# A change to a kernel

A Trainium2 kernel in raw Bass. Each change is traced through the code before it is run; then its result is given, and at the end why.

## The inputs

The reference program's inputs, by name, type and shape:

~~~text
L0_attn_x: float32 [2, 2048, 256]
L0_attn_Wq_w: float32 [256, 256]
L0_attn_Wq_b: float32 [256]
L0_attn_Wk_w: float32 [256, 256]
L0_attn_Wk_b: float32 [256]
L0_attn_Wv_w: float32 [256, 256]
L0_attn_Wv_b: float32 [256]
L0_attn_convq_w: float32 [256, 256, 3]
L0_attn_convq_b: float32 [256]
L0_attn_convk_w: float32 [256, 256, 3]
L0_attn_convk_b: float32 [256]
L0_attn_qproj_w: float32 [256, 512]
L0_attn_qproj_b: float32 [256]
L0_attn_kproj_w: float32 [256, 512]
L0_attn_kproj_b: float32 [256]
L0_attn_tau1_w: float32 [512, 1, 3]
L0_attn_tau1_b: float32 [512]
L0_attn_tau2_w: float32 [16, 512, 1]
L0_attn_tau2_b: float32 [16]
L0_attn_del1_w: float32 [512, 1, 3]
L0_attn_del1_b: float32 [512]
L0_attn_del2_w: float32 [16, 512, 1]
L0_attn_del2_b: float32 [16]
L0_attn_out_w: float32 [256, 256]
L0_attn_out_b: float32 [256]
L0_ffn_weight: float32 [256, 256]
L0_ffn_bias: float32 [256]
L0_ffn_delta_w: float32 [256, 8]
L0_ffn_delta_act: float32 [1]
~~~

## The kernel

This version passes the check below. Parts that the changes do not touch are left out, as marked.

~~~python
from contextlib import ExitStack
import concourse.bass as bass
from concourse import mybir
F32 = mybir.dt.float32
I32 = mybir.dt.int32
F32R = mybir.dt.float32r
BF16 = mybir.dt.bfloat16
ALU = mybir.AluOpType
ACT = mybir.ActivationFunctionType
AX = mybir.AxisListType
P = 128
NB, L, D = 2, 2048, 256
H, DK = 16, 16
CT = D // P
TAPS = 3
LP = L + TAPS - 1
CH = 512
NQ = L // CH
NCHUNK = NB * NQ
TT = CH // P
HG = 4
NG = NB * H // HG
NIT = NG * NQ
KT = L // P
HALF = P // 2
HH = HG // 2
K_PARTS = (0, 0, 1)
Q_PARTS = (0, 1, 0)
TERMS = len(K_PARTS)
ROW_AUG = TERMS * DK
ROW_MAX = ROW_AUG + 2
K_S = ROW_MAX
K_ST = ROW_MAX + 2
VW = DK + 1
ZW = 64
BLOCK = 32
NBLK = D // BLOCK
EPS = 1e-5
TINY = 1e-30
LN2 = 0.6931471805599453
ROOT_START = float(0x5F3759DF)
NEWTON = 3
EXPONENT = 0x7F800000
THREE = ((0, 0), (0, 1), (1, 0))
GROUP_DMAS = 2 * (2 * TERMS + 1)
def chain(eng, sem, base=0):
    count = [0]
    def link(instruction):
        count[0] += 1
        instruction.then_inc(sem, 1)
        eng.wait_ge(sem, base + count[0])
    link.count = count
    return link
def high(eng, part, x):
    return eng.tensor_copy(part, x)
def low(eng, part, x, high_part):
    return eng.tensor_tensor(part, x, high_part.bitcast(F32), ALU.subtract)
def quantise(nc, link, v, x, n, work, scratch, small, factor):
# ... lines 59 to 61 left out
    link(nc.vector.tensor_reduce(p2, blocks(x), AX.X, ALU.max, apply_absolute_value=True))
# ... lines 63 to 76 left out
def layer_kernel(nc, t, out):
    dram = lambda name, shape, dt: nc.dram_tensor(name, shape, dt, kind="Internal").ap()
    k_parts = dram("k_parts", [2, NB, H, DK, L], F32)
    q_parts = dram("q_parts", [2, NB, H, DK, L], F32)
    delta_parts = dram("delta_parts", [2, NB, H, L], F32)
# ... lines 82 to 85 left out
    with ExitStack() as top:
        def sb(ctx, name, shape, dt=F32):
            return ctx.enter_context(nc.sbuf_tensor(name, shape, dt))
        def sem(name):
            return top.enter_context(nc.semaphore(name))
        ps = top.enter_context(nc.psum_tensor("ps", [P, 8, CH], F32))
        k_set = sb(top, "k_set", [P, 2, HH, L], F32R)
        q_set = sb(top, "q_set", [P, 2, HH, L], F32R)
        v_all = sb(top, "v_all", [P, NB * KT, H, VW])
        ident_f = sb(top, "ident_f", [P, P])
        bv_bc = sb(top, "bv_bc", [P, D])
# ... lines 97 to 100 left out
        dve_chain = sem("dve_chain")
        def group_load(eng, g, done, cols=slice(0, L)):
            b, h0 = g // (H // HG), g % (H // HG) * HG
            for n in range(GROUP_DMAS):
                half, r = n // (GROUP_DMAS // 2), n % (GROUP_DMAS // 2)
                heads = slice(h0 + HH * half, h0 + HH * (half + 1))
                base = HALF * half
                if r < 2 * TERMS:
                    dst, src, parts = (k_set, k_parts, K_PARTS) if r < TERMS else (q_set, q_parts, Q_PARTS)
                    r %= TERMS
                    eng.dma_start(dst[base + DK * r:base + DK * (r + 1), g % 2, :, cols].bitcast(F32),
                                  src[parts[r], b, heads, :, cols].rearrange("h d l -> d h l")).then_inc(done, 16)
                else:
                    eng.dma_start(k_set[base + ROW_AUG:base + ROW_AUG + 2, g % 2, :, cols].bitcast(F32),
                                  delta_parts[:, b, heads, cols]).then_inc(done, 16)
        loads_of = lambda groups: 16 * GROUP_DMAS * (NQ + groups - 1)
        UNITS = HH * TT * NQ
        LEAD = 12
        DEFER = 3
        W_AT, FT_AT = (22, 0), (25, UNITS // 2)
        O_AT = {(28 + n, 8 * a + 5): ("o", n, a) for n in range(3) for a in range(TT)}
        items = []
        for j in range(NIT):
            for u in range(UNITS):
                items.append((j, u))
                if u == DEFER - 1 and j > 0:
                    items.append((j - 1, "rows"))
                if (j, u) == FT_AT:
                    items.append((j, "ft"))
                if (j, u) in O_AT:
                    items.append((j, O_AT[j, u]))
        items.append((NIT - 1, "rows"))
        rows_at = {j: s for s, (j, u) in enumerate(items) if u == "rows"}
        o_at = {u[1:]: s for s, (j, u) in enumerate(items) if (j, u) in [(k[0], v) for k, v in O_AT.items()]}
        PER = UNITS + 1
        SLOTS = 2 * KT
        s_bank = lambda s: 4 + 2 * (s % 2)
        warm_exp = sb(top, "warm_exp", [P, 1])
        nm = sb(top, "nm", [P, HG * TT])
        nm_pad = sb(top, "nm_pad", [P, P], F32R)
        nm_parts = nm_pad[:, 0:2 * HG * TT].rearrange("p (h t q) -> p h t q", h=HG, t=2)
        nm_rows = sb(top, "nm_rows", [2 * HG * TT, P], F32R)
        nm_max, nm_high, pad_zero, rows_set = sem("nm_max"), sem("nm_high"), sem("pad_zero"), sem("rows_set")
        ROWS_INC = 16 * HG
        mx = sb(top, "mx", [P, 2, 2, HH, TT, NQ])
        s_full, s_free = sem("s_full"), sem("s_free")
        nm_ready, group_loaded = sem("nm_ready"), sem("group_loaded")
        def rows_of(half, count):
            return slice(HALF * half, HALF * half + count)
        def place_of(j, u):
            if j == 0:
                return u % (HH * TT) // HH, u % HH, u // (HH * TT)
            return u // (HH * NQ), u // NQ % HH, u % NQ
        def s_unit(pe, s):
            j, u = items[s]
            if s >= 2:
                pe.wait_ge(s_free, s - 1)
            g, lo = j // NQ, j % NQ * CH
            qt, jh, kc = place_of(j, u)
            if j == 0 and (qt, jh) == (0, 0):
                pe.wait_ge(group_loaded, 16 * GROUP_DMAS * (kc + 1))
            if u == 0 and j % NQ == 0 and j > 0:
                pe.wait_ge(group_loaded, loads_of(g + 1))
            for half in range(2):
                r = rows_of(half, K_S)
                last = nc.tensor.matmul(ps[:, s_bank(s) + half, :], q_set[r, g % 2, jh, lo + qt * P:lo + (qt + 1) * P],
                                        k_set[r, g % 2, jh, kc * CH:(kc + 1) * CH], start=True, stop=True)
            last.then_inc(s_full, 1)
        def max_unit(dve, s):
            j, u = items[s]
            dve.wait_ge(s_full, s + 1)
            qt, jh, kc = place_of(j, u)
            b0 = s_bank(s)
            nc.vector.tensor_reduce(mx[:, j % 2, :, jh, qt, kc], ps[:, b0:b0 + 2, :], AX.X, ALU.max).then_inc(s_free, 1)
        def rows_turn(pe, s):
            j, u = items[s]
            pe.wait_ge(s_free, s - 1)
            pe.wait_ge(nm_ready, j + 1)
            nc.tensor.transpose(ps[:, s_bank(s), 0:P], nm_pad[:].bitcast(F32), ident_f[:]).then_inc(s_full, 1)
        def rows_copy(dve, s):
            j, u = items[s]
            dve.wait_ge(s_full, s + 1)
            if j > 0:
                dve.wait_ge(rows_set, j * ROWS_INC)
            nc.vector.tensor_copy(nm_rows[:], ps[0:2 * HG * TT, s_bank(s), 0:P]).then_inc(s_free, 1)
        def row_maxima(dve, s):
            j, u = items[s]
            dve.wait_ge(s_free, s + 1)
            if j > 0:
                dve.wait_ge(nm_ready, j)
            nc.vector.tensor_reduce(nm[:], mx[:, j % 2].rearrange("p a j q c -> p (a j q) c"), AX.X, ALU.max, negate=True).then_inc(nm_max, 1)
        def split_max(pool, j):
            pool.wait_ge(nm_max, j + 1)
            if j > 0:
                pool.wait_ge(s_full, rows_at[j - 1] + 1)
            cols = nm[:].rearrange("p (h q) -> p h q", h=HG)
            high(nc.gpsimd, nm_parts[:, :, 0], cols).then_inc(nm_high, 1)
            pool.wait_ge(nm_high, j + 1)
            low(nc.gpsimd, nm_parts[:, :, 1], cols, nm_parts[:, :, 0]).then_inc(nm_ready, 1)
        def rows_store(sp, j):
            sp.wait_ge(s_free, rows_at[j] + 1)
            g, lo = j // NQ, j % NQ * CH
            for h in range(HG):
                row = HALF * (h // HH) + ROW_MAX
                sp.dma_start(q_set[row:row + 2, g % 2, h % HH, lo:lo + CH].bitcast(F32).rearrange("t (a l) -> t a l", a=TT),
                             nm_rows[h * 2 * TT:(h + 1) * 2 * TT, :].bitcast(F32)).then_inc(rows_set, 16)
        early = top.enter_context(ExitStack())
        q_sp = sb(early, "q_sp", [P, CT, 2, CH], F32R)
        k_sp = sb(early, "k_sp", [P, CT, 2, CH], F32R)
# ... lines 210 to 229 left out
        W_CONV, W_PROJ = 2 * CT * TAPS * D, 2 * 2 * CT * D
# ... lines 231 to 251 left out
        N_DW = 8
        v_bank = lambda n, v: 5 if (n, v) == (0, 1) else 2
        TD_BANK = 3
        COMBOS = [(k, c, r) for c in range(CT) for r in range(2) for k in range(2)]
        ONE_EACH = lambda *places: [int(p in places) for p in range(15)]
        PRE_STEP = {2: ONE_EACH(6, 9, 10, 13, 14)} | {n: ONE_EACH(5, 6, 9, 10, 13, 14) for n in range(3, 7)} | {7: [1] * 13 + [0, 0]}
        DVE_PLACES = ((0, 1, 2), (3, 4, 5), (6,), (7, 8, 9), (10,), (11, 12, 13), (14,))
# ... lines 259 to 271 left out
        def x_load(eng, n):
            b, lo = n // NQ, n % NQ * CH
            eng.dma_start(x_c[:, n % 2], t["x_t"][:, :, b, lo:lo + CH + TAPS - 1].rearrange("c p l -> p c l")).then_inc(x_loaded[n % 2], 16)
        with nc.Block() as block:
            @block.sync
            def _(sp):
                def store_parts(dst, src, n, o, done):
                    b, lo = n // NQ, n % NQ * CH
                    sp.dma_start(dst[:, b, 2 * HG * o:2 * HG * (o + 1), :, lo:lo + CH].rearrange("t h d l -> (h d) t l"),
                                 src[:, o].bitcast(F32)).then_inc(done, 16)
                for s in (1, 0):
                    side = "qk"[s]
                    sp.dma_start(proj[:, s, CT:], t[f"proj{side}"].rearrange("(a p) o -> p a o", p=P)[:, CT:]).then_inc(w_loaded[s], 16)
                    sp.dma_start(conv[:, s], t[f"conv{side}"].rearrange("(a p) t c -> p a t c", p=P)).then_inc(w_loaded[s], 16)
                    sp.dma_start(proj[:, s, :CT], t[f"proj{side}"].rearrange("(a p) o -> p a o", p=P)[:, :CT]).then_inc(w_in_loaded, 16)
                    sp.dma_start(w_in[:, s], t[f"w{side}"].rearrange("(a p) i -> p a i", p=P)).then_inc(w_in_loaded, 16)
                sp.dma_start(biases[:], t["biases"]).then_inc(w_in_loaded, 16)
                x_load(sp, 0)
                sp.dma_start(wv_t[:], t["wv"].rearrange("(a p) o -> p a o", p=P)).then_inc(wv_loaded, 16)
                sp.dma_start(bv_bc[:], t["bv"].partition_broadcast(P)).then_inc(wv_loaded, 16)
                x_load(sp, 1)
                for n in range(NCHUNK):
                    b, lo = n // NQ, n % NQ * CH
                    if n + 2 < NCHUNK:
                        sp.wait_ge(conv_done, 8 * n + 8)
                        sp.wait_ge(x_ready, n + 1)
                        x_load(sp, n + 2)
                    sp.wait_ge(td_ready, n + 1)
                    sp.dma_start(tau_rows[b, :, lo:lo + CH], td[0:H, :]).then_inc(tau_stored, 16)
                    sp.wait_ge(tau_stored, 16 * (n + 1))
                    if n > 0:
                        sp.wait_ge(q_evac, CT * n)
                    for o in range(CT):
                        src = tau_rows[b, 2 * HG * o:2 * HG * (o + 1), lo:lo + CH].unsqueeze(1).broadcast_to([2 * HG, DK, CH])
                        sp.dma_start(tau_r[:, o], src).then_inc(tau_loaded, 16)
                    if 0 < n <= NQ:
                        sp.wait_ge(k_stored, 16 * CT * n)
                        sp.wait_ge(q_stored, 16 * CT * n)
                        sp.wait_ge(d_stored, 16 * n)
                        if n > 1:
                            sp.wait_ge(group_loaded, 16 * GROUP_DMAS * (n - 1))
                        group_load(sp, 0, group_loaded, slice((n - 1) * CH, n * CH))
                    for o in range(CT):
                        sp.wait_ge(k_split, CT * n + o + 1)
                        store_parts(k_parts, k_sp, n, o, k_stored)
                    if n == NCHUNK - 1:
                        rows_store(sp, 0)
                    sp.wait_ge(d_split, n + 1)
                    sp.dma_start(delta_parts[:, b, :, lo:lo + CH].rearrange("t h l -> h t l"), d_sp[32:32 + H].bitcast(F32)).then_inc(d_stored, 16)
                    for o in range(CT):
                        sp.wait_ge(q_split, CT * n + o + 1)
                        store_parts(q_parts, q_sp, n, o, q_stored)
            @block.gpsimd
            def _(pool):
                nc.gpsimd.memset(ident_f[:], 0.0).then_inc(ident_ready, 1)
                nc.gpsimd.memset(eps_col[:], EPS).then_inc(ident_ready, 1)
                nc.gpsimd.memset(nm_pad[:].bitcast(F32), 0.0).then_inc(pad_zero, 1)
                pool.wait_ge(ident_ready, 2)
                nc.gpsimd.affine_select(out=ident_f[:], in_=ident_f[:], compare_op=ALU.not_equal, fill=1.0, base=0,
                                        pattern=[[-1, P]], channel_multiplier=1).then_inc(ident_ready, 1)
                def split_low(n):
                    pool.wait_ge(x_high, n + 1)
                    low(nc.gpsimd, x_p[:, n % 2, 1], x_c[:, n % 2], x_p[:, n % 2, 0]).then_inc(x_ready, 1)
                    pool.wait_ge(x_ready, n + 1)
                for n, ones in enumerate((k_set[:].bitcast(F32), q_set[:].bitcast(F32), v_all[:, :, :, DK:VW])):
                    if n == 2:
                        split_low(0)
                        pool.wait_ge(beta_full, 2)
                    nc.gpsimd.memset(ones, 1.0).then_inc(ones_set, 1)
                    pool.wait_ge(ones_set, n + 1)
                pool.wait_ge(pad_zero, 1)
                for n in range(NCHUNK):
                    if n + 1 < NCHUNK:
                        split_low(n + 1)
                    if n == NCHUNK - 1:
                        split_max(pool, 0)
                        pool.wait_ge(nm_ready, 1)
                    pool.wait_ge(d_high, n + 1)
                    low(nc.gpsimd, d_sp[32:32 + H, 1], td[32:32 + H], d_sp[32:32 + H, 0]).then_inc(d_split, 1)
                    pool.wait_ge(d_split, n + 1)
                    for o in range(CT):
                        pool.wait_ge(q_high, CT * n + o + 1)
                        low(nc.gpsimd, q_sp[:, o, 1], qx[:, o], q_sp[:, o, 0]).then_inc(q_split, 1)
                        pool.wait_ge(q_split, CT * n + o + 1)
            @block.scalar
            def _(act):
# ... lines 358 to 370 left out
                def split_high(n):
                    act.wait_ge(x_loaded[n % 2], 16 * (n // 2 + 1))
                    if n >= 2:
                        act.wait_ge(q_full, CT * (n - 1))
                    nc.scalar.activation(x_p[:, n % 2, 0], x_c[:, n % 2], ACT.Copy).then_inc(x_high, 1)
# ... lines 376 to 381 left out
                def gelu(n):
                    for j, (k, c, r) in enumerate(COMBOS):
                        act.wait_ge(conv_done, 8 * n + j + 1)
                        nc.scalar.activation(hid[:, k, c, r], hid[:, k, c, r], ACT.Gelu).then_inc(gelu_done, 1)
# ... lines 386 to 428 left out
            def _(dve):
# ... lines 430 to 508 left out
                def pre_max(n, place):
                    for s in (s for p in DVE_PLACES[place] for s in pre_at.get((n, p), ())):
                        j, u = items[s]
                        if u == "rows":
                            rows_copy(dve, s)
                            continue
                        max_unit(dve, s)
                        if u == UNITS - 1:
                            row_maxima(dve, s)
                for n in range(NCHUNK):
                    more = n + 1 < NCHUNK
                    if more:
# ... lines 521 to 546 left out
            def _(pe):
# ... lines 548 to 565 left out
                def beta(s, order):
                    for o in range(CT):
                        cols = slice(P * o, P * (o + 1))
                        for k in range(TAPS):
                            group = [(d_t[:, s, c, k, cols], b_in[:, s, c:c + 1]) for c in range(CT)]
                            if k == 1:
                                group += [(proj[:, s, CT + m, cols], b_conv[:, s, m:m + 1]) for m in range(CT)]
                            for n, (w, v) in enumerate(group):
                                last = nc.tensor.matmul(ps[:, 6 + order, o * 3 + k:o * 3 + k + 1], w, v, start=(n == 0), stop=(n == len(group) - 1))
                    last.then_inc(beta_full, 1)
                def project(n, side, o, done, place):
                    terms = [(c, tap, k) for c in range(CT) for tap in range(TAPS) for k in THREE]
                    for m, (c, tap, (kw, kx_)) in enumerate(terms):
                        mm = nc.tensor.matmul(ps[:, o, :], m_p[:, kw, side, c, tap, P * o:P * (o + 1)], x_p[:, n % 2, kx_, c, tap:tap + CH],
                                              start=(m == 0), stop=(m == len(terms) - 1))
                        if m == len(terms) - 1:
                            mm.then_inc(done, 1)
                        if m % 6 == 5:
                            pre_scores(n, place + m // 6)
# ... lines 585 to 601 left out
                    last.then_inc(td_full, 1)
                def pre_scores(n, place):
                    for s in pre_at.get((n, place), ()):
                        if items[s][1] == "rows":
                            rows_turn(pe, s)
                        else:
                            s_unit(pe, s)
                beta(1, 0)
                pe.wait_ge(m_out, 2 * TAPS)
                for n in range(NCHUNK):
# ... lines 612 to 650 left out
        CD = TT * D
# ... lines 652 to 657 left out
        A_INC = 16 * (HG + CT)
        Z_SETS = ((0, NQ), (NQ, NQ + 2), (NQ + 2, NQ + 3), (NQ + 3, NCHUNK))
        z_set_of = lambda n: next(k for k, (lo, hi) in enumerate(Z_SETS) if lo <= n < hi)
        def z_load(sp, k):
            for n in range(*Z_SETS[k]):
                sp.dma_start(z[:, n], z_rows[n].rearrange("g h (s e) -> (g h s) e", e=ZW)).then_inc(z_loaded[k], 16)
        def z_reciprocal(dve, k):
            lo, hi = Z_SETS[k]
            dve.wait_ge(z_loaded[k], 16 * (hi - lo))
            nc.vector.reciprocal(rz[:, lo:hi], z[:, lo:hi]).then_inc(z_ready, 1)
        def z_store(sp, k):
            sp.wait_ge(z_ready, k + 1)
            for n in range(*Z_SETS[k]):
                sp.dma_start(rz_rows[n].rearrange("g h (s e) -> (g h s) e", e=ZW), rz[:, n]).then_inc(z_stored[k], 16)
# ... lines 672 to 683 left out
        with ExitStack() as s3:
# ... lines 685 to 691 left out
            EARLY, BY_DVE = 3, 5
# ... lines 693 to 715 left out
            AHEAD = 2
            E_BUFS = 4
            ST_BUFS = 3
# ... lines 719 to 724 left out
            st_full = sem("st_full")
# ... lines 726 to 731 left out
            TILES = KT * HG
            Z_AT = NIT // NB
            LAST = (NIT - 1) * KT
            PROJECT_AT = {x0 + a: (n, a) for n, x0 in ((3, LAST - 3), (4, LAST + 1), (5, LAST + 10)) for a in range(TT)}
            PVW = CH // 2
            st_bank = lambda n: 1 + n % ST_BUFS
            with nc.Block() as block:
                @block.tensor
                def _(pe):
                    def block_of(dst, p, a):
                        nc.tensor.matmul(dst, ones3[:], bias3[:, 0, 0, :], start=True, stop=False)
                        nc.tensor.matmul(dst, ident_f[:], x_in[:, p, a, :], start=False, stop=False)
# ... lines 744 to 746 left out
                    def loaded(n):
                        pe.wait_ge(x_in_loaded[n % 2], 16 * (n // 2 + 1))
                        pe.wait_ge(a_norm, n + 1)
                    def unread(bank, pairs):
                        for m in range(pairs):
                            for half in range(2):
                                r = rows_of(half, K_S)
                                nc.tensor.matmul(ps[:, bank + half, :], q_set[r, (NG - 1) % 2, 0, 0:P], k_set[r, (NG - 1) % 2, 0, 0:CH], start=True, stop=True)
                    def s_item(s):
                        j, u = items[s]
                        if isinstance(u, tuple):
                            n, a = u[1:]
                            pe.wait_ge(s_free, s - 1)
                            if a == 0:
                                loaded(n)
                            if (n, a) == (0, 0):
                                pe.wait_ge(bias_ready, 1)
                            block_of(ps[:, s_bank(s), 0:D], n % 2, a).then_inc(s_full, 1)
                            return
                        if u == "ft":
                            pe.wait_ge(s_free, s - 1)
                            pe.wait_ge(fq_ready, 1)
                            for c in range(CT):
                                for o in range(CT):
                                    last = nc.tensor.transpose(ps[:, s_bank(s), c * D + o * P:c * D + (o + 1) * P], w_quant[:, o, P * c:P * (c + 1)], ident_f[:])
                            last.then_inc(s_full, 1)
                            return
                        if s == len(items) - 1:
                            pe.wait_ge(s_free, s - 1)
                            unread(s_bank(s), 4)
                        if u == "rows":
                            rows_turn(pe, s)
                        else:
                            s_unit(pe, s)
                    def st(x, jh):
                        i, kt = x // KT, x % KT
                        g, lo = i // NQ, i % NQ * CH
                        if kt == 0 and jh == 0:
                            pe.wait_ge(rows_set, ROWS_INC * (i + 1))
                        for half in range(2):
                            n = HG * x + HH * jh + half
                            if n >= ST_BUFS:
                                pe.wait_ge(e_ready, n - ST_BUFS + 1)
                            r = rows_of(half, K_ST)
                            nc.tensor.matmul(ps[:, st_bank(n), :], k_set[r, g % 2, jh, kt * P:(kt + 1) * P],
                                             q_set[r, g % 2, jh, lo:lo + CH], start=True, stop=True).then_inc(st_full, 1)
                    def pv_half(i, kt, part):
                        x = KT * i + kt
                        if part == 0:
                            if kt == 0 and i > 0:
                                pe.wait_ge(att_evac, i)
                            if i % NQ == 0 and kt % 4 == 0:
                                pe.wait_ge(v_ready, 4 * (i // NQ) + kt // 4 + 1)
                            pe.wait_ge(e_ready, HG * (x + 1))
                        for h in range(HG):
                            last = nc.tensor.matmul(ps[32 * h:32 * (h + 1), 0, PVW * part:PVW * (part + 1)], v_grp[:, kt, h, :],
                                                    e[:, x % E_BUFS, h * CH + PVW * part:h * CH + PVW * (part + 1)],
                                                    start=(kt == 0 and part == 0), stop=(kt == KT - 1 and part == 1), skip_group_check=True)
                        if part == 1:
                            last.then_inc(pv_done, 1)
                    def project(n, a):
                        if a == 0:
                            loaded(n)
                            if n < 5:
                                pe.wait_ge(s_free, len(items))
                            elif n == 5:
                                pe.wait_ge(y_ready, 4)
                            elif n == 7:
                                pe.wait_ge(y_ready, 7)
                        last = block_of(tok(o_bank(n), a), n % 2, a)
                        if a % 2:
                            last.then_inc(o_full, 1)
# ... lines 819 to 854 left out
                            st(x, jh)
                    issued = PRE
                    for i in range(NIT):
                        goal = items.index((i + 2, LEAD)) if i + 2 < NIT else len(items) - 1
                        due = goal - issued
                        slots = SLOTS * 3 // 4 if i == NIT - 2 else SLOTS
                        first = issued
                        for k in range(KT):
                            x = KT * i + k
                            for jh in range(HH):
# ... lines 865 to 867 left out
                                while issued < first + min(due, due * (2 * k + jh + 1) // slots):
                                    s_item(issued)
                                    issued += 1
                                if i == NIT - 2 and 2 * k + jh == slots:
                                    s_item(len(items) - 1)
                            if x in PROJECT_AT:
                                project(*PROJECT_AT[x])
                    for n in range(NCHUNK):
# ... lines 876 to 884 left out
                def _(act):
                    def root_of(k, n):
                        act.wait_ge(mean[k], n + 1 if k else n + 1 - BY_DVE)
                        nc.scalar.activation(std[:, k, n], mv[:, k, n, :, 1], ACT.Sqrt, bias=eps_col[:]).then_inc(root[k], 1)
                    def norm(k, n, bank0, dst, done):
                        act.wait_ge(affine[k], n + 1 if k else n + 1 - BY_DVE)
                        for a in range(TT):
                            last = nc.scalar.activation(dst[:, a], tok(bank0, a), ACT.Identity, scale=rstd[:, k, n, a:a + 1], bias=shift[:, k, n, a:a + 1])
                        last.then_inc(done, 1)
                    def finish(n):
                        if n >= 2:
                            act.wait_ge(out_stored[n % 2], 16 * (n // 2))
                        norm(1, n, f_bank(n), o_sb[:, n % 2], out_ready)
# ... lines 898 to 948 left out
                def _(dve):
                    norm_count = [0, 0]
                    def norm_link(k, instruction):
                        instruction.then_inc(chain_norm[k], 1)
                        norm_count[k] += 1
                        dve.wait_ge(chain_norm[k], norm_count[k])
                    def run_items(first, last):
                        for s in range(first, last):
                            j, u = items[s]
                            if u == "ft":
                                dve.wait_ge(s_full, s + 1)
                                dve.wait_ge(fd_exp, 2)
                                link = chain(dve, chain_fw)
                                link(nc.vector.tensor_scalar(fw[:], ps[:, s_bank(s), :].rearrange("p (i o) -> p i o", i=CT), act_factor[:], 0.25, ALU.mult, ALU.mult))
                                nc.vector.engine_nop().then_inc(s_free, 1)
                                link(high(nc.vector, fw_p[:, 0], fw[:]))
                                low(nc.vector, fw_p[:, 1], fw[:], fw_p[:, 0]).then_inc(fw_ready, 1)
                                continue
                            if u == "rows":
                                rows_copy(dve, s)
                                continue
                            if isinstance(u, tuple):
                                n, a = u[1:]
                                dve.wait_ge(s_full, s + 1)
                                if n == 2:
                                    dve.wait_ge(v_ready, 4 * NG)
                                nc.vector.tensor_copy(y_of[n][:, a], ps[:, s_bank(s), 0:D]).then_inc(s_free, 1)
                                dve.wait_ge(s_free, s + 1)
                                norm_link(0, nc.vector.bn_stats(stats[:, 0, n, a], y_of[n][:, a]))
                                continue
                            if (j, u) == (Z_AT + 3, 0):
                                z_reciprocal(dve, 0)
                            if u == 0 and j >= 2:
                                dve.wait_ge(nm_max, j - 1)
                            max_unit(dve, s)
                            if u == UNITS - 1:
                                row_maxima(dve, s)
                    W_STEP = 6
                    w_first = items.index(W_AT)
                    cursor = [w_first]
# ... lines 989 to 992 left out
                    def link_and_run(instruction):
                        w_link(instruction)
                        run_items(cursor[0], cursor[0] + W_STEP)
                        cursor[0] += W_STEP
# ... lines 997 to 999 left out
                    def pace():
                        upto = min(cursor[0] + pace_step[0], len(items))
                        run_items(cursor[0], upto)
                        cursor[0] = upto
# ... lines 1004 to 1016 left out
                    def gathered(k, n):
                        for a in range(TT):
                            last = nc.vector.bn_aggr(mv[:, k, n, a], stats[:, k, n, a])
                        if k == 1 or n >= BY_DVE:
                            last.then_inc(mean[k], 1)
                        else:
                            norm_link(k, last)
                    def scale_shift(k, n):
                        dve.wait_ge(root[k], n + 1 if k else n + 1 - BY_DVE)
                        norm_link(k, nc.vector.reciprocal(rstd[:, k, n], std[:, k, n]))
                        nc.vector.scalar_tensor_tensor(shift[:, k, n], mv[:, k, n, :, 0], -1.0, rstd[:, k, n], ALU.mult, ALU.mult).then_inc(affine[k], 1)
                    def inverse_roots(lo, hi):
                        var, r, v = std[:, 0, lo:hi], rstd[:, 0, lo:hi], shift[:, 0, lo:hi]
                        def link(instruction):
                            norm_link(0, instruction)
                            pace()
                        link(nc.vector.tensor_scalar(var, mv[:, 0, lo:hi, :, 1], EPS, None, ALU.add))
                        link(nc.vector.tensor_scalar(r.bitcast(I32), var.bitcast(I32), -0.5, ROOT_START, ALU.mult, ALU.add))
                        for _ in range(NEWTON):
                            link(nc.vector.scalar_tensor_tensor(v, r, -0.5, var, ALU.mult, ALU.mult))
                            link(nc.vector.tensor_tensor(v, v, r, ALU.mult))
                            link(nc.vector.scalar_tensor_tensor(r, v, 1.5, r, ALU.add, ALU.mult))
                        link(nc.vector.scalar_tensor_tensor(v, mv[:, 0, lo:hi, :, 0], -1.0, r, ALU.mult, ALU.mult))
# ... lines 1040 to 1043 left out
                    def link(instruction):
                        quant_link(instruction)
                        pace()
                    def scales(n):
                        dve.wait_ge(y_ready, n + 1)
                        link(nc.vector.tensor_reduce(p2, blocks(y_of[n]), AX.X, ALU.max, apply_absolute_value=True))
                        link(nc.vector.tensor_scalar(p2, p2, TINY, None, ALU.max))
                        link(nc.vector.tensor_scalar(p2.bitcast(I32), p2.bitcast(I32), EXPONENT, None, ALU.bitwise_and))
                        link(nc.vector.tensor_scalar(sc, p2, 0.25, act_factor[:], ALU.mult, ALU.mult))
                        link(nc.vector.reciprocal(rs, sc))
                        link(nc.vector.tensor_tensor(blocks(work[:]), blocks(y_of[n]), wide(rs), ALU.mult))
                    def steps(n):
                        link(nc.vector.tensor_scalar(work[:], work[:], 6.0, -6.0, ALU.min, ALU.max))
                        link(nc.vector.tensor_scalar(scr[:].bitcast(I32), work[:].bitcast(I32), EXPONENT, None, ALU.bitwise_and))
                        link(nc.vector.tensor_scalar(scr[:], scr[:], 1.0, 0.75 * 2.0**23, ALU.max, ALU.mult))
                    def lift(n):
                        link(nc.vector.tensor_tensor(work[:], work[:], scr[:], ALU.add))
# ... lines 1061 to 1066 left out
                    def rounds(n):
                        lift(n)
                        settle(n)
                    def normalised(n):
                        for a in range(TT):
                            src = y_of[n][:, a] if n < EARLY else tok(o_bank(n), a)
                            last = nc.vector.tensor_scalar(y_of[n][:, a], src, rstd[:, 0, n, a:a + 1], shift[:, 0, n, a:a + 1], ALU.mult, ALU.add)
                        last.then_inc(y_ready, 1)
# ... lines 1075 to 1085 left out
                    rounds(0)
                    pace_step[0] = 0
                    run_items(cursor[0], len(items))
                    z_reciprocal(dve, 1)
                    gathered(0, 1)
                    gathered(0, 2)
                    inverse_roots(1, EARLY)
                    normalised(1)
                    scales(1)
                    steps(1)
# ... lines 1096 to 1147 left out
                def _(pool):
                    def refill(g, c):
                        b, h0 = g // (H // HG), g % (H // HG) * HG
                        nc.gpsimd.tensor_copy(v_grp[:, 4 * c:4 * (c + 1), :, 0:VW],
                                              v_all[:, b * KT + 4 * c:b * KT + 4 * (c + 1), h0:h0 + HG, :]).then_inc(v_ready, 1)
                    def biases():
                        pool.wait_ge(ffn_loaded, 16 * 4)
                        link = chain(pool, bias_cut)
                        link(nc.gpsimd.memset(bias3[:], 0.0))
                        link(nc.gpsimd.memset(ones3[:], 0.0))
                        link(nc.gpsimd.tensor_copy(ident_b[:], ident_f[:]))
                        for k, row in enumerate((0, 32, 64)):
                            link(nc.gpsimd.memset(ones3[row:row + 1], 1.0))
                            for r in range(2):
                                link(nc.gpsimd.tensor_copy(bias3[row:row + 1, :, r], bias_in[row:row + 1]))
                            if k < 2:
                                link(nc.gpsimd.tensor_copy(cut[:], bias_in[:]))
                                link(nc.gpsimd.tensor_copy(cut_f[:], cut[:]))
                                link(nc.gpsimd.tensor_tensor(bias_in[:], bias_in[:], cut_f[:], ALU.subtract))
                        pool.sem_inc(bias_ready, 1)
                    def normalise(n):
                        p = n % 2
                        pool.wait_ge(a_loaded[p], A_INC * (n // 2 + 1))
                        nc.gpsimd.tensor_tensor(a_t[p], a_t[p], r_t[p], ALU.mult).then_inc(a_norm, 1)
                    nc.gpsimd.memset(v_grp[:], 0.0).then_inc(v_zero, 1)
                    pool.wait_ge(v_zero, 1)
                    for c in range(4):
                        refill(0, c)
                    biases()
                    for i in range(NIT):
                        g = i // NQ
                        if i == Z_AT + 8:
                            normalise(0)
                            normalise(1)
                        if i in (NIT - 4, NIT - 3):
                            normalise(i - (NIT - 4) + 2)
                        for c in range(4):
                            if c == 2 and i + 1 < NIT:
                                split_max(pool, i + 1)
                            if i % NQ == NQ - 1 and i + 1 < NIT:
                                pool.wait_ge(pv_done, KT * i + 4 * (c + 1))
                                refill(g + 1, c)
                    for n in range(4, NCHUNK):
                        normalise(n)
# ... lines 1192 to 1198 left out
                    def out_store(n):
                        sp.wait_ge(out_ready, n + 1)
                        sp.dma_start(out[n * CH:(n + 1) * CH, :].rearrange("(a p) d -> p a d", p=P), o_sb[:, n % 2]).then_inc(out_stored[n % 2], 16)
# ... lines 1202 to 1257 left out
def kernel(**inputs):
# ... lines 1259 to 1281 left out
    t = {k[3:]: nc.dram_tensor(k, v.shape, mybir.dt.from_np(v.dtype), kind="ExternalInput").ap() for k, v in arrays.items()}
    out = nc.dram_tensor("out", (NB * L, D), F32, kind="ExternalOutput").ap()
# ... lines 1284 to 1287 left out
~~~

## The check

Each version is built for the chip and then run in the instruction-level simulator with its race detector on. The run must end, and the outputs must be finite and agree with the reference within bounds. A version can fail by a data race, a semaphore race, a deadlock, NaN or inf, wrong values, a read of memory that it has not written, or a refusal by the build. The simulator fills memory that was never written with NaN and refuses most reads of bytes that still belong to an earlier tile.

## Change 1, to the kernel above

~~~diff
--- before.py
+++ after.py
@@ -42,7 +42,7 @@
 NEWTON = 3
 EXPONENT = 0x7F800000
 THREE = ((0, 0), (0, 1), (1, 0))
-GROUP_DMAS = 2 * (2 * TERMS + 1)
+GROUP_DMAS = 2 * (TERMS + HH * TERMS + 1)
 def chain(eng, sem, base=0):
     count = [0]
     def link(instruction):
@@ -90,7 +90,7 @@
             return top.enter_context(nc.semaphore(name))
         ps = top.enter_context(nc.psum_tensor("ps", [P, 8, CH], F32))
         k_set = sb(top, "k_set", [P, 2, HH, L], F32R)
-        q_set = sb(top, "q_set", [P, 2, HH, L], F32R)
+        q_set = sb(top, "q_set", [P, 2, NQ, HH, CH], F32R)
         v_all = sb(top, "v_all", [P, NB * KT, H, VW])
         ident_f = sb(top, "ident_f", [P, P])
         bv_bc = sb(top, "bv_bc", [P, D])
@@ -101,47 +101,46 @@
         dve_chain = sem("dve_chain")
         def group_load(eng, g, done, cols=slice(0, L)):
             b, h0 = g // (H // HG), g % (H // HG) * HG
-            for n in range(GROUP_DMAS):
-                half, r = n // (GROUP_DMAS // 2), n % (GROUP_DMAS // 2)
+            whole = [c for c in range(NQ) if cols.start <= c * CH < cols.stop]
+            chunks = slice(whole[0], whole[-1] + 1)
+            for half in range(2):
+                base = HALF * half
                 heads = slice(h0 + HH * half, h0 + HH * (half + 1))
-                base = HALF * half
-                if r < 2 * TERMS:
-                    dst, src, parts = (k_set, k_parts, K_PARTS) if r < TERMS else (q_set, q_parts, Q_PARTS)
-                    r %= TERMS
-                    eng.dma_start(dst[base + DK * r:base + DK * (r + 1), g % 2, :, cols].bitcast(F32),
-                                  src[parts[r], b, heads, :, cols].rearrange("h d l -> d h l")).then_inc(done, 16)
-                else:
-                    eng.dma_start(k_set[base + ROW_AUG:base + ROW_AUG + 2, g % 2, :, cols].bitcast(F32),
-                                  delta_parts[:, b, heads, cols]).then_inc(done, 16)
+                for r in range(TERMS):
+                    rows = slice(base + DK * r, base + DK * (r + 1))
+                    eng.dma_start(k_set[rows, g % 2, :, cols].bitcast(F32),
+                                  k_parts[K_PARTS[r], b, heads, :, cols].rearrange("h d l -> d h l")).then_inc(done, 16)
+                    for jh in range(HH):
+                        eng.dma_start(q_set[rows, g % 2, chunks, jh, :].bitcast(F32),
+                                      q_parts[Q_PARTS[r], b, heads.start + jh, :, cols].rearrange("d (c l) -> d c l", l=CH)).then_inc(done, 16)
+                eng.dma_start(k_set[base + ROW_AUG:base + ROW_AUG + 2, g % 2, :, cols].bitcast(F32),
+                              delta_parts[:, b, heads, cols]).then_inc(done, 16)
         loads_of = lambda groups: 16 * GROUP_DMAS * (NQ + groups - 1)
         UNITS = HH * TT * NQ
-        LEAD = 12
-        DEFER = 3
+        LEAD = 14
+        DEFER = 2
         W_AT, FT_AT = (22, 0), (25, UNITS // 2)
         O_AT = {(28 + n, 8 * a + 5): ("o", n, a) for n in range(3) for a in range(TT)}
         items = []
         for j in range(NIT):
             for u in range(UNITS):
                 items.append((j, u))
-                if u == DEFER - 1 and j > 0:
-                    items.append((j - 1, "rows"))
                 if (j, u) == FT_AT:
                     items.append((j, "ft"))
                 if (j, u) in O_AT:
                     items.append((j, O_AT[j, u]))
-        items.append((NIT - 1, "rows"))
-        rows_at = {j: s for s, (j, u) in enumerate(items) if u == "rows"}
+        last_unit = {j: s for s, (j, u) in enumerate(items) if u == UNITS - 1}
         o_at = {u[1:]: s for s, (j, u) in enumerate(items) if (j, u) in [(k[0], v) for k, v in O_AT.items()]}
-        PER = UNITS + 1
         SLOTS = 2 * KT
         s_bank = lambda s: 4 + 2 * (s % 2)
         warm_exp = sb(top, "warm_exp", [P, 1])
+        mn = sb(top, "mn", [P, HG * TT, 2])
         nm = sb(top, "nm", [P, HG * TT])
-        nm_pad = sb(top, "nm_pad", [P, P], F32R)
-        nm_parts = nm_pad[:, 0:2 * HG * TT].rearrange("p (h t q) -> p h t q", h=HG, t=2)
-        nm_rows = sb(top, "nm_rows", [2 * HG * TT, P], F32R)
-        nm_max, nm_high, pad_zero, rows_set = sem("nm_max"), sem("nm_high"), sem("pad_zero"), sem("rows_set")
-        ROWS_INC = 16 * HG
+        nm_pad = sb(top, "nm_pad", [P, BLOCK], F32R)
+        nm_parts = nm_pad[:].rearrange("p (a t r) -> p a t r", a=2, t=2)
+        nm_rows = sb(top, "nm_rows", [P, BLOCK], F32R)
+        mx_folded, nm_max, nm_high, nm_turned, rows_set = sem("mx_folded"), sem("nm_max"), sem("nm_high"), sem("nm_turned"), sem("rows_set")
+        ROWS_INC = 16 * 2 * (P // BLOCK)
         mx = sb(top, "mx", [P, 2, 2, HH, TT, NQ])
         s_full, s_free = sem("s_full"), sem("s_free")
         nm_ready, group_loaded = sem("nm_ready"), sem("group_loaded")
@@ -155,7 +154,7 @@
             j, u = items[s]
             if s >= 2:
                 pe.wait_ge(s_free, s - 1)
-            g, lo = j // NQ, j % NQ * CH
+            g = j // NQ
             qt, jh, kc = place_of(j, u)
             if j == 0 and (qt, jh) == (0, 0):
                 pe.wait_ge(group_loaded, 16 * GROUP_DMAS * (kc + 1))
@@ -163,7 +162,7 @@
                 pe.wait_ge(group_loaded, loads_of(g + 1))
             for half in range(2):
                 r = rows_of(half, K_S)
-                last = nc.tensor.matmul(ps[:, s_bank(s) + half, :], q_set[r, g % 2, jh, lo + qt * P:lo + (qt + 1) * P],
+                last = nc.tensor.matmul(ps[:, s_bank(s) + half, :], q_set[r, g % 2, j % NQ, jh, qt * P:(qt + 1) * P],
                                         k_set[r, g % 2, jh, kc * CH:(kc + 1) * CH], start=True, stop=True)
             last.then_inc(s_full, 1)
         def max_unit(dve, s):
@@ -171,39 +170,34 @@
             dve.wait_ge(s_full, s + 1)
             qt, jh, kc = place_of(j, u)
             b0 = s_bank(s)
-            nc.vector.tensor_reduce(mx[:, j % 2, :, jh, qt, kc], ps[:, b0:b0 + 2, :], AX.X, ALU.max).then_inc(s_free, 1)
-        def rows_turn(pe, s):
-            j, u = items[s]
-            pe.wait_ge(s_free, s - 1)
-            pe.wait_ge(nm_ready, j + 1)
-            nc.tensor.transpose(ps[:, s_bank(s), 0:P], nm_pad[:].bitcast(F32), ident_f[:]).then_inc(s_full, 1)
-        def rows_copy(dve, s):
-            j, u = items[s]
-            dve.wait_ge(s_full, s + 1)
-            if j > 0:
-                dve.wait_ge(rows_set, j * ROWS_INC)
-            nc.vector.tensor_copy(nm_rows[:], ps[0:2 * HG * TT, s_bank(s), 0:P]).then_inc(s_free, 1)
-        def row_maxima(dve, s):
-            j, u = items[s]
-            dve.wait_ge(s_free, s + 1)
-            if j > 0:
-                dve.wait_ge(nm_ready, j)
-            nc.vector.tensor_reduce(nm[:], mx[:, j % 2].rearrange("p a j q c -> p (a j q) c"), AX.X, ALU.max, negate=True).then_inc(nm_max, 1)
+            nc.vector.tensor_reduce(mx[:, j % 2, :, jh, qt, kc], ps[:, b0:b0 + 2, :], AX.X, ALU.max, negate=True).then_inc(s_free, 1)
         def split_max(pool, j):
+            pool.wait_ge(s_free, last_unit[j] + 1)
+            parts = mx[:, j % 2].rearrange("p a j q c -> p (a j q) c")
+            nc.gpsimd.tensor_tensor(mn[:], parts[:, :, 0:2], parts[:, :, 2:4], ALU.min).then_inc(mx_folded, 1)
+            pool.wait_ge(mx_folded, j + 1)
+            nc.gpsimd.tensor_tensor(nm[:], mn[:, :, 0], mn[:, :, 1], ALU.min).then_inc(nm_max, 1)
             pool.wait_ge(nm_max, j + 1)
             if j > 0:
-                pool.wait_ge(s_full, rows_at[j - 1] + 1)
-            cols = nm[:].rearrange("p (h q) -> p h q", h=HG)
+                pool.wait_ge(nm_turned, j)
+            cols = nm[:].rearrange("p (a r) -> p a r", a=2)
             high(nc.gpsimd, nm_parts[:, :, 0], cols).then_inc(nm_high, 1)
             pool.wait_ge(nm_high, j + 1)
             low(nc.gpsimd, nm_parts[:, :, 1], cols, nm_parts[:, :, 0]).then_inc(nm_ready, 1)
+        def rows_turn(dve, j):
+            dve.wait_ge(nm_ready, j + 1)
+            if j > 0:
+                dve.wait_ge(rows_set, j * ROWS_INC)
+            nc.vector.transpose(nm_rows[:].bitcast(F32), nm_pad[:].bitcast(F32)).then_inc(nm_turned, 1)
         def rows_store(sp, j):
-            sp.wait_ge(s_free, rows_at[j] + 1)
-            g, lo = j // NQ, j % NQ * CH
-            for h in range(HG):
-                row = HALF * (h // HH) + ROW_MAX
-                sp.dma_start(q_set[row:row + 2, g % 2, h % HH, lo:lo + CH].bitcast(F32).rearrange("t (a l) -> t a l", a=TT),
-                             nm_rows[h * 2 * TT:(h + 1) * 2 * TT, :].bitcast(F32)).then_inc(rows_set, 16)
+            sp.wait_ge(nm_turned, j + 1)
+            g = j // NQ
+            for half in range(2):
+                row = HALF * half + ROW_MAX
+                rows = q_set[row:row + 2, g % 2, j % NQ].rearrange("t j (q l) -> t (j q) l", q=TT)
+                for b in range(P // BLOCK):
+                    first = BLOCK * b + BLOCK // 2 * half
+                    sp.dma_start(rows[:, :, BLOCK * b:BLOCK * (b + 1)].bitcast(F32), nm_rows[first:first + BLOCK // 2, :].bitcast(F32)).then_inc(rows_set, 16)
         early = top.enter_context(ExitStack())
         q_sp = sb(early, "q_sp", [P, CT, 2, CH], F32R)
         k_sp = sb(early, "k_sp", [P, CT, 2, CH], F32R)
@@ -325,7 +319,6 @@
             def _(pool):
                 nc.gpsimd.memset(ident_f[:], 0.0).then_inc(ident_ready, 1)
                 nc.gpsimd.memset(eps_col[:], EPS).then_inc(ident_ready, 1)
-                nc.gpsimd.memset(nm_pad[:].bitcast(F32), 0.0).then_inc(pad_zero, 1)
                 pool.wait_ge(ident_ready, 2)
                 nc.gpsimd.affine_select(out=ident_f[:], in_=ident_f[:], compare_op=ALU.not_equal, fill=1.0, base=0,
                                         pattern=[[-1, P]], channel_multiplier=1).then_inc(ident_ready, 1)
@@ -339,7 +332,6 @@
                         pool.wait_ge(beta_full, 2)
                     nc.gpsimd.memset(ones, 1.0).then_inc(ones_set, 1)
                     pool.wait_ge(ones_set, n + 1)
-                pool.wait_ge(pad_zero, 1)
                 for n in range(NCHUNK):
                     if n + 1 < NCHUNK:
                         split_low(n + 1)
@@ -509,12 +501,9 @@
                 def pre_max(n, place):
                     for s in (s for p in DVE_PLACES[place] for s in pre_at.get((n, p), ())):
                         j, u = items[s]
-                        if u == "rows":
-                            rows_copy(dve, s)
-                            continue
                         max_unit(dve, s)
-                        if u == UNITS - 1:
-                            row_maxima(dve, s)
+                        if u == DEFER - 1 and j > 0:
+                            rows_turn(dve, j - 1)
                 for n in range(NCHUNK):
                     more = n + 1 < NCHUNK
                     if more:
@@ -602,10 +591,7 @@
                     last.then_inc(td_full, 1)
                 def pre_scores(n, place):
                     for s in pre_at.get((n, place), ()):
-                        if items[s][1] == "rows":
-                            rows_turn(pe, s)
-                        else:
-                            s_unit(pe, s)
+                        s_unit(pe, s)
                 beta(1, 0)
                 pe.wait_ge(m_out, 2 * TAPS)
                 for n in range(NCHUNK):
@@ -747,11 +733,6 @@
                     def loaded(n):
                         pe.wait_ge(x_in_loaded[n % 2], 16 * (n // 2 + 1))
                         pe.wait_ge(a_norm, n + 1)
-                    def unread(bank, pairs):
-                        for m in range(pairs):
-                            for half in range(2):
-                                r = rows_of(half, K_S)
-                                nc.tensor.matmul(ps[:, bank + half, :], q_set[r, (NG - 1) % 2, 0, 0:P], k_set[r, (NG - 1) % 2, 0, 0:CH], start=True, stop=True)
                     def s_item(s):
                         j, u = items[s]
                         if isinstance(u, tuple):
@@ -771,16 +752,10 @@
                                     last = nc.tensor.transpose(ps[:, s_bank(s), c * D + o * P:c * D + (o + 1) * P], w_quant[:, o, P * c:P * (c + 1)], ident_f[:])
                             last.then_inc(s_full, 1)
                             return
-                        if s == len(items) - 1:
-                            pe.wait_ge(s_free, s - 1)
-                            unread(s_bank(s), 4)
-                        if u == "rows":
-                            rows_turn(pe, s)
-                        else:
-                            s_unit(pe, s)
+                        s_unit(pe, s)
                     def st(x, jh):
                         i, kt = x // KT, x % KT
-                        g, lo = i // NQ, i % NQ * CH
+                        g = i // NQ
                         if kt == 0 and jh == 0:
                             pe.wait_ge(rows_set, ROWS_INC * (i + 1))
                         for half in range(2):
@@ -789,7 +764,7 @@
                                 pe.wait_ge(e_ready, n - ST_BUFS + 1)
                             r = rows_of(half, K_ST)
                             nc.tensor.matmul(ps[:, st_bank(n), :], k_set[r, g % 2, jh, kt * P:(kt + 1) * P],
-                                             q_set[r, g % 2, jh, lo:lo + CH], start=True, stop=True).then_inc(st_full, 1)
+                                             q_set[r, g % 2, i % NQ, jh, :], start=True, stop=True).then_inc(st_full, 1)
                     def pv_half(i, kt, part):
                         x = KT * i + kt
                         if part == 0:
@@ -855,9 +830,9 @@
                             st(x, jh)
                     issued = PRE
                     for i in range(NIT):
-                        goal = items.index((i + 2, LEAD)) if i + 2 < NIT else len(items) - 1
+                        goal = items.index((i + 2, LEAD)) if i + 2 < NIT else len(items)
                         due = goal - issued
-                        slots = SLOTS * 3 // 4 if i == NIT - 2 else SLOTS
+                        slots = SLOTS * 5 // 8 if i == NIT - 2 else SLOTS
                         first = issued
                         for k in range(KT):
                             x = KT * i + k
@@ -868,8 +843,6 @@
                                 while issued < first + min(due, due * (2 * k + jh + 1) // slots):
                                     s_item(issued)
                                     issued += 1
-                                if i == NIT - 2 and 2 * k + jh == slots:
-                                    s_item(len(items) - 1)
                             if x in PROJECT_AT:
                                 project(*PROJECT_AT[x])
                     for n in range(NCHUNK):
@@ -964,9 +937,6 @@
                                 link(high(nc.vector, fw_p[:, 0], fw[:]))
                                 low(nc.vector, fw_p[:, 1], fw[:], fw_p[:, 0]).then_inc(fw_ready, 1)
                                 continue
-                            if u == "rows":
-                                rows_copy(dve, s)
-                                continue
                             if isinstance(u, tuple):
                                 n, a = u[1:]
                                 dve.wait_ge(s_full, s + 1)
@@ -979,10 +949,10 @@
                             if (j, u) == (Z_AT + 3, 0):
                                 z_reciprocal(dve, 0)
                             if u == 0 and j >= 2:
-                                dve.wait_ge(nm_max, j - 1)
+                                dve.wait_ge(mx_folded, j - 1)
                             max_unit(dve, s)
-                            if u == UNITS - 1:
-                                row_maxima(dve, s)
+                            if u == DEFER - 1:
+                                rows_turn(dve, j - 1)
                     W_STEP = 6
                     w_first = items.index(W_AT)
                     cursor = [w_first]
@@ -1086,9 +1056,10 @@
                     rounds(0)
                     pace_step[0] = 0
                     run_items(cursor[0], len(items))
-                    z_reciprocal(dve, 1)
                     gathered(0, 1)
                     gathered(0, 2)
+                    rows_turn(dve, NIT - 1)
+                    z_reciprocal(dve, 1)
                     inverse_roots(1, EARLY)
                     normalised(1)
                     scales(1)
~~~

### Trace

1. Hunks in diff order.
- `GROUP_DMAS` goes from 14 to 2*(3+6+1)=20.
- `q_set` becomes [P,2,NQ,HH,CH], and `group_load` splits q per head.
- `LEAD` is 14 and `DEFER` 2. "rows" items, `rows_at` and `PER` go; `last_unit` comes.
- `mn` is added, `nm_pad` and `nm_rows` become [P,32]. `pad_zero` goes; `mx_folded` and `nm_turned` come. `ROWS_INC`=128.
- `s_unit` and `st` index `q_set` anew. `max_unit` negates.
- `split_max` folds on GpSimd, `rows_turn` is a DVE transpose, `rows_store` makes 8 DMAs.
- The `nm_pad` memset and its wait go. `pre_max`, `pre_scores`, `s_item` and `run_items` lose the rows branches; `unread` goes.
- The PE goal at the end is `len(items)`, with slots 20 at i=30. DVE calls `rows_turn(dve, NIT - 1)` after both `gathered`.

2. Group load. Per half there are 3 k DMAs, 3*2 q DMAs and one delta: 10, so 20 in all, matching the constant. For `cols`=slice(0,512), `whole`=[0], `chunks`=0:1; q destination is [16,1,512], source [16,512] split to [16,1,512]. For slice(1536,2048), `whole`=[3]. For slice(0,L), chunks 0:4, destination [16,4,512]. Head `heads.start + jh` lands in slot jh, as `s_unit` reads it. Token t sits at chunk t//512, and `q_set[r, g % 2, j % NQ, jh, qt*P...]` reads that. The final count 16*20*11=3520 is used consistently through `loads_of`.

3. Is the memset of the five-dimensional `q_set[:]` legal? After the partition it has 2,4,2,512: four free dims. The Trainium skill's SBUF page gives an operand four step/count pairs with the partition count carried apart, so it fits even unmerged. It still supplies ones to rows 48 and 49, which no q DMA (rows 0:48) overwrites.

4. Column order. `mx` at parity j%2 flattens to (a j q)=16 by c=4. `parts[:, :, 0:2]` min `parts[:, :, 2:4]` gives [P,16,2], and the second min gives [P,16]. Each entry is minus a maximum because of `negate=True`, and the min of negatives is minus the overall maximum: the same value as before. `nm_parts` columns are a*16+t*8+r, 32 in all, so `nm_pad` is fully written before the transpose and its zero fill is unneeded.

5. Transpose. The Trainium skill's VectorE page says the DVE transposes 32×32 blocks independently. Input [128,32] is four blocks: `nm_rows[32b+c, l] = nm_pad[32b+l, c]`. `rows_store` takes rows 32b+16*half .. +16, that is (t, j, q). The destination `t (j q) l` merges since the j step 512 equals 4*128; the slice 32b:32b+32 gives [2,8,32]=512 elements, the source 16*32=512 in the same order. For half=1, b=3: first=112, rows 112..127, tokens 96..127 of each q tile. Correct. 2*4 DMAs*16=128=`ROWS_INC`.

6. `mx` reuse. DVE writes parity j%2 again at j+2; `if u == 0 and j >= 2: dve.wait_ge(mx_folded, j - 1)` demands fold j-2 done. At j=2 the wait is 1, at j=31 it is 30. Only the first min reads `mx`, and it carries that increment. `pre_max` never reaches j=2. Closed.

7. Does GpSimd read finished maxima? `pool.wait_ge(s_free, last_unit[j] + 1)`: each item, "ft" and "o" included, raises `s_free` once, from one FIFO engine. For j=0 the wait is 32. Right.

8. `nm` and `nm_pad` reuse. May `nm` of j+1 be written while `low` of j reads it? The write follows `s_free` at last_unit[j+1]+1; DVE gets there only after `rows_turn(j)` at u=1 of j+1, which waits `nm_ready` j+1, raised by that `low`. Ordered. `mn` is guarded by the `nm_max` wait, `nm_pad` by `nm_turned` j.

9. `nm_rows` reuse. `dve.wait_ge(rows_set, j * ROWS_INC)` waits for all 8 DMAs of j-1 before overwriting, so DMAs of two j never share `rows_set` in flight. PE's `ROWS_INC * (i + 1)` can be met only by rows i. The destination rows 50,51 and 114,115 are not read by S matmuls (`K_S`=50), and `st` of j-8 precedes S units of j on in-order PE.

10. Preload. PRE_STEP sums to 5+24+13=42 items: 0..31 of j=0, then u 0..9 of j=1. Chunk 7 takes items 29..41 at places 0..12; item 31 is at place 2, item 33 (u=1) at place 4. So DVE now waits for `nm_ready` 1 inside `DVE_PLACES[1]`; before, the rows item (index 35) was at place 6. GpSimd's `split_max(pool, 0)` first needs chunk 6's `d_high` and `q_high`. If those hung on DVE work after place 4 of chunk 7, a cycle would form. The DVE lines that show it are left out, so this stays a risk, not a finding. SP's `rows_store(sp, 0)` comes after the k stores and blocks nothing DVE needs for `rows_turn(0)`, whose j>0 wait is absent.

11. Steady loop deadlock? At i=0 the goal is index(2,14)=78, due 36. Item (2,1), index 65, is the 24th and goes out at slot 22. For a common i, (i+2,1) goes at slot 20, ahead of `st` for i+1, which starts two tiles early, around slot 28. DVE then waits on split_max(i+1), which for i%4==3 sits behind `pv_done` 16i+8. PE first depends on this at (i+2,4), 23rd item, slot 23 (k=11), since it needs (i+2,2) freed. The printed order of PV is partly left out, but tile k=7 is due well before. With "o" items at i=27, due is 36 and (29,4) is 25th: slot 23 again. No cycle seen.

12. Tail. i=30 issues (31,14..31), 18 items by slot 20. DVE finishes `run_items`, two `gathered` with only its own waits, then `rows_turn(31)`. GpSimd's split_max(31) at i=30 has no `pv_done` wait. Rows 31 are thus stored before PE's wait near k=14. `project(3)` at k=13 needs `s_free` = len(items), reachable after the last max. At i=31 due=0. `z_reciprocal(dve, 1)` now comes later, so the turn cannot be held by z loads.

13. Quantising with six items per link from (22,0): "ft" moved from offset 117 to 32*3+17=113. Eighteen links (108) still fit. The body of `quantise` is left out, but its 18 or so lines and its twin `scales`/`steps`/`lift` (6+3+1 plus `settle`) suggest about a dozen. If "ft" were reached before `fq_ready`, it would hang; the margin looks ample.

14. Space and names. `nm_pad` and `nm_rows` shrink by 384 bytes each and `mn` adds 128. Semaphores grow by one. GpSimd's new operands are all SBUF; the transpose is SBUF to SBUF. No printed line still uses `PER`, `rows_at` or `pad_zero`.

15. Weighing. No fault follows from the printed lines. The riskiest new access is the transpose of `nm_pad` into `nm_rows`, closed by `dve.wait_ge(nm_ready, j + 1)` and `dve.wait_ge(rows_set, j * ROWS_INC)`. The remaining doubt is a deadlock at the earlier preload turn. The forecast is a pass.

Verdict before the run: it passes the check (chance of passing: 80 in 100).

### Result

The version was refused by the build.

~~~text
AssertionError: tensor_tensor on nc.gpsimd: min with in0 dt.float32, in1 dt.float32 and out dt.float32 has no Pool-engine datapath: with a floating-point out the Pool engine runs only pow, or add, subtract and mult on floating-point inputs (neuron-cc: NCC_IBIR766 "the Pool engine only supports pow/add/subtract/mult for float TensorTensor", or NCC_IXCG966 / NCC_IXCG083 when in0 is a 32- or 64-bit integer); use nc.vector.tensor_tensor
  line 1255, in kernel: layer_kernel(nc, t, out)
  line 318, in layer_kernel: @block.gpsimd
  line 339, in _: split_max(pool, 0)
  line 177, in split_max: nc.gpsimd.tensor_tensor(mn[:], parts[:, :, 0:2], parts[:, :, 2:4], ALU.min).then_inc(mx_folded, 1)
~~~

## Trying a fix

The build refuses `nc.gpsimd.tensor_tensor(mn[:], parts[:, :, 0:2], parts[:, :, 2:4], ALU.min)` at its line 177, reached from `split_max(pool, 0)`. `mx` and `mn` are both dt.float32, and with a floating-point output a `tensor_tensor` on the Pool engine runs only pow, or add, subtract and mult on floating-point inputs. The change set this off when it replaced the DVE reduction `row_maxima` by folds on GpSimd. The next line, the min of `mn` into `nm`, has the same slip. A repair can run both mins on an engine that has them, after the last `max_unit` of j, while keeping `mx_folded` and `nm_max`. The Vector engine fits: it writes `mx`, and the message names it. Each min then needs a wait on its predecessor's semaphore. The subtract in `low` is allowed and stays on GpSimd.

~~~diff
--- before.py
+++ after.py
@@ -130,5 +130,4 @@
                 if (j, u) in O_AT:
                     items.append((j, O_AT[j, u]))
-        last_unit = {j: s for s, (j, u) in enumerate(items) if u == UNITS - 1}
         o_at = {u[1:]: s for s, (j, u) in enumerate(items) if (j, u) in [(k[0], v) for k, v in O_AT.items()]}
         SLOTS = 2 * KT
@@ -172,10 +171,14 @@
             b0 = s_bank(s)
             nc.vector.tensor_reduce(mx[:, j % 2, :, jh, qt, kc], ps[:, b0:b0 + 2, :], AX.X, ALU.max, negate=True).then_inc(s_free, 1)
+        def row_maxima(dve, s):
+            j, u = items[s]
+            dve.wait_ge(s_free, s + 1)
+            if j > 0:
+                dve.wait_ge(nm_ready, j)
+            parts = mx[:, j % 2].rearrange("p a j q c -> p (a j q) c")
+            nc.vector.tensor_tensor(mn[:], parts[:, :, 0:2], parts[:, :, 2:4], ALU.min).then_inc(mx_folded, 1)
+            dve.wait_ge(mx_folded, j + 1)
+            nc.vector.tensor_tensor(nm[:], mn[:, :, 0], mn[:, :, 1], ALU.min).then_inc(nm_max, 1)
         def split_max(pool, j):
-            pool.wait_ge(s_free, last_unit[j] + 1)
-            parts = mx[:, j % 2].rearrange("p a j q c -> p (a j q) c")
-            nc.gpsimd.tensor_tensor(mn[:], parts[:, :, 0:2], parts[:, :, 2:4], ALU.min).then_inc(mx_folded, 1)
-            pool.wait_ge(mx_folded, j + 1)
-            nc.gpsimd.tensor_tensor(nm[:], mn[:, :, 0], mn[:, :, 1], ALU.min).then_inc(nm_max, 1)
             pool.wait_ge(nm_max, j + 1)
             if j > 0:
@@ -503,4 +506,6 @@
                         j, u = items[s]
                         max_unit(dve, s)
+                        if u == UNITS - 1:
+                            row_maxima(dve, s)
                         if u == DEFER - 1 and j > 0:
                             rows_turn(dve, j - 1)
@@ -952,4 +957,6 @@
                                 dve.wait_ge(mx_folded, j - 1)
                             max_unit(dve, s)
+                            if u == UNITS - 1:
+                                row_maxima(dve, s)
                             if u == DEFER - 1:
                                 rows_turn(dve, j - 1)
~~~

Both float mins now run on the Vector engine, once for each j, after `s_free` shows its last `mx` write done. The wait on `nm_ready` j protects `nm` and `mn`; it is already met, since `rows_turn` of j-1 ran at u=1. `mx_folded` and `nm_max` keep their counts and no space is added. What the refusal may still hide is a deadlock at the earlier preload turn, whose surroundings are left out, or a fault in the new transpose or DMAs. A pass is likelier. Chance of passing: 77 in 100.

The patched version passed the check.

The run confirms that both float mins build on the Vector engine and that the whole check passes; the patched version was not run on a chip. The patch cures the fault. It gives up one part of the change, the fold on GpSimd: DVE does it again, in two instructions with a wait between them. The wait on `nm_ready` j adds no order, as `rows_turn` already supplies it. Neither it nor the removal of `last_unit` was tested alone. The min of `mn` into `nm` is not on the next line, as written above: it stands two lines below the refused one, after the wait on `mx_folded`.

## Why change 1 failed

What decides is the pair of operation and dtype of a `tensor_tensor` on the Pool engine, a rule that the build's message states. The refusal comes while the instruction is being built, before any semaphore or schedule counts. Before the change `row_maxima` made this reduction on the Vector engine, and `split_max` gave GpSimd only a copy and an `ALU.subtract`, both of which it accepts.

On a chip. The build refuses this version, so no program exists and nothing reaches a chip.

The trace in hindsight. Step 14 fell short: "GpSimd's new operands are all SBUF" is true, but it tested the memory and not the pair of operation and dtype. Step 15 then put the remaining doubt on the preload deadlock and forecast a pass, which was wrong. Step 4 checked that the min of negatives is arithmetically right, and steps 6 to 8 ordered its reads and writes, all assuming that the engine accepts a float32 `ALU.min` between two tensors. Every other GpSimd `tensor_tensor` printed there uses `ALU.subtract` or `ALU.mult`, so `ALU.min` was the new form that needed a rule.

Step 10 left the preload turn as a deadlock risk. The patched version keeps the turn at `u == DEFER - 1` and passes, so that risk did not materialise in the check. Step 13's "the margin looks ample" rested on an estimate, and the patched version, which leaves those counts alone, shows no failure there.

To carry over. When a change moves an elementwise or reducing step to GpSimd, check the ALU operation together with the input and output dtypes for that engine: a `tensor_tensor` there with a floating-point output takes only pow, or add, subtract or mult on floating-point inputs, even when all operands lie in SBUF.
